# A change to a kernel

A Trainium2 kernel in raw Bass. Each change is traced through the code before it is run; then its result is given, and at the end why.

## The inputs

From the reference program:

~~~python
kernel_name = 'mk_vit_tower_cls_d1_tok_img768_r4_8ad60f'
~~~

The reference program's inputs, by name, type and shape:

~~~text
x: float32 [64, 3, 224, 224]
cls_tok: float32 [1, 1, 192]
L0_tok_W: float32 [192, 768]
L0_tok_b: float32 [192]
L0_attn_W_in: float32 [192, 768]
L0_attn_conv_w: float32 [4, 384, 384]
L0_attn_conv_b: float32 [384]
L0_attn_W_x: float32 [384, 32]
L0_attn_W_dt: float32 [384, 384]
L0_attn_b_dt: float32 [384]
L0_attn_A_log: float32 [384, 16]
L0_attn_D: float32 [384]
L0_attn_W_out: float32 [384, 192]
L0_attn_gamma: float32 [192]
L0_attn_beta: float32 [192]
L0_ffn_switch_w: float32 [192, 8]
L0_ffn_switch_b: float32 [8]
L0_ffn_w1: float32 [8, 192, 768]
L0_ffn_b1: float32 [8, 768]
L0_ffn_w2: float32 [8, 768, 192]
L0_ffn_b2: float32 [8, 192]
~~~

## The kernel

This version passes the check below. Parts that the changes do not touch are left out, as marked.

~~~python
from contextlib import ExitStack
import concourse.bass as bass
from concourse import mybir
F32 = mybir.dt.float32
I32 = mybir.dt.int32
BF16 = mybir.dt.bfloat16
U32 = mybir.dt.uint32
ALU = mybir.AluOpType
ACT = mybir.ActivationFunctionType
AX = mybir.AxisListType
ds = bass.ds
P = 128
IMAGES = 64
PAIRS = IMAGES // 2
PATCHES = 196
L = PATCHES + 1
TOK = IMAGES * L
N2 = 2 * L
H0 = 99
HSTEP = L - H0
DIM = 192
DLO = DIM - P
PD = 768
KP = PD // P
INNER = 384
MB = INNER // P
NS = 16
LEAD = 3
TAPS = 4
E = 8
FF = 768
KF = FF // P
CAP = int(1.25 * TOK / E)
COLS = 2 * IMAGES
TS = 256
TILES = TOK // TS + E
SLOTS = TILES * TS
GRING = 4
FULL = TILES // GRING * GRING
SC = SLOTS // P
NOBODY = 1 << 15
BISECT = 29
EPS = 1e-5
SP = 4
NG = NS // SP
NQ = P // 32
UNITS = MB * NG
BUFS = 6
LAG = 3
REP = 16 * SP
DDU = 16 * MB * NQ
PIECES = (0, 2, 3)
POOL0 = 5
POOL_SET = 8 + 2 * GRING
ARENA = 43800
W_HI = FF + FF // 2
W_DOWN = KF * DIM
def need(eng, sem, count):
    if not isinstance(count, int) or count > 0:
        eng.wait_ge(sem, count)
def build(nc, x, cls_tok, tok_w, tok_b, w_inx, w_zlo, w_zhi, conv_w, conv_b, w_x, w_dt, b_dt, a_log, d_skip, w_out, gamma,
          beta, sw_w, sw_b, w_pack, b2, out):
    rows_dram = nc.dram_tensor("rows_scratch", (TOK, 2 * DIM), F32, kind="Internal").ap()
    slot_dram = nc.dram_tensor("slot_scratch", (SLOTS, 1), I32, kind="Internal").ap()
    gate_dram = nc.dram_tensor("gate_scratch", (TOK, 2), F32, kind="Internal").ap()
    ddu_dram = nc.dram_tensor("delta_du_scratch", (2, MB, 32, 2, NQ, N2), F32, kind="Internal").ap()
    with ExitStack() as ctx:
        def sb(name, shape, dt=F32):
            return ctx.enter_context(nc.sbuf_tensor(name, shape, dt))
        def sem(name):
            return ctx.enter_context(nc.semaphore(name))
# ... lines 72 to 97 left out
        def carve(parts, *shape):
            n = 1
            for k in shape:
                n *= k
            v = arena[0:parts, at[0]:at[0] + n]
            at[0] += n + n % 2
            if len(shape) == 2:
                v = v.rearrange("p (a b) -> p a b", a=shape[0])
            elif len(shape) == 3:
                v = v.rearrange("p (a b c) -> p a b c", a=shape[0], b=shape[1])
            elif len(shape) == 4:
                v = v.rearrange("p (a b c d) -> p a b c d", a=shape[0], b=shape[1], c=shape[2])
            return v
# ... lines 111 to 117 left out
        spv = carve(P, MB, N2)
        spe = carve(P, MB, N2)
        ddu = carve(P, MB, 2, N2)
        delta, du = ddu[:, :, 0, :], ddu[:, :, 1, :]
        rep = [carve(P, 2, NQ, N2) for _ in range(MB)]
        bcf = carve(P, N2)
        c_rep = [carve(P, NG, N2) for _ in range(2)]
        bc3 = [carve(P, L).bitcast(BF16) for _ in range(2)]
        y = carve(P, MB, N2)
        hb_at = at[0]
        hb = [carve(P, NQ, N2) for _ in range(BUFS)]
        rows = [carve(H0, 4, 2 * DIM) for _ in range(2)]
        h2_lo = carve(P, 4, H0)
        h2_hi = carve(P, 4, H0)
        st1, st2, st3 = (carve(H0, 4, 6) for _ in range(3))
        mv1, mv2, mv3 = (carve(H0, 4, 2) for _ in range(3))
        rs1, rs2, rs3 = (carve(H0, 4) for _ in range(3))
        nb1, nb2, nb3 = (carve(H0, 4) for _ in range(3))
        raw_taps = arena[:, hb_at:hb_at + TAPS * MB * INNER].rearrange("p (t k n) -> p t k n", t=TAPS, k=MB)
        raw_win = y.rearrange("p a b -> p (a b)")[:, 0:MB * DIM].rearrange("p (k n) -> p k n", k=MB)
        a_end = at[0]
        at[0] = 0
        ex = carve(H0, COLS, E)
        oh = carve(H0, E, COLS)
        member = carve(H0, E, COLS)
        place = carve(H0, E, COLS)
        sel = carve(H0, E, COLS)
        tot = carve(H0, E, COLS)
# ... lines 146 to 157 left out
        before = carve(H0, H0)
# ... lines 159 to 184 left out
        banks = ctx.enter_context(nc.psum_tensor("banks", [P, 8 * 512], F32))
        pb = [banks[:, 512 * i:512 * (i + 1)] for i in range(8)]
        decay = [banks[:, 1024 * i + 512 - N2:1024 * i + 512 + N2] for i in range(2)]
        ps_b, ps_y = pb[4:6]
# ... lines 189 to 220 left out
        s_bc3 = sem("bc_parts_ready")
        s_bb = sem("b_spread")
        s_cb = sem("c_spread")
        s_spa = sem("softplus_abs")
        s_spe = sem("softplus_exp")
        s_spt = sem("softplus_rounded")
        s_spc = sem("softplus_rest")
        s_spl = sem("softplus_ln")
        s_spd = sem("softplus_sum")
        s_delta = sem("delta_ready")
        s_du = sem("du_ready")
        s_a = sem("decay_ready")
        s_bx = sem("bx_ready")
        s_scan = sem("scan_done")
        s_mulp = sem("hc_by_gpsimd_ready")
        s_cc = sem("c_copied")
        s_pow = [sem(f"deviation_ready{i}") for i in range(3)]
        s_var = [sem(f"variance_ready{i}") for i in range(3)]
        s_ddu = sem("delta_du_stored")
        s_rep = [sem(f"delta_du_spread{m}") for m in range(MB)]
        s_oev = sem("out_product_copied")
        s_dx = sem("skip_product_done")
        s_onorm = sem("out_normalised")
        s_ysum = sem("state_sum_done")
        s_yev = sem("y_ready")
        s_opmm = sem("out_product_done")
# ... lines 247 to 259 left out
        s_lgmm = sem("logits_product_done")
# ... lines 261 to 289 left out
        s_put = [sem(f"tile_rows_stored{i}") for i in range(2)]
        CLEAR = 5
        CONSTS = 20
        BC, DT, Z = MB, MB + 1, 2 * MB + 1
        OUT, BT, ROUTE = 3, 20, 22
        TOKS, FT, CS = (10, 11), (16, 17), (14, 15, 18, 19)
        K_OF = (0, 1, 2, 5, 6, 7, 8, 9, 12, 13)
        def kbank(k, odd):
            return ps_k2[(k + odd) % 2]
        def hidden_part(g, f):
            r = g % 2
            if f < 4:
                return ps_hid[r][f % 2][:, f // 2 * TS:(f // 2 + 1) * TS]
            return ps_last[f - 4][:, r * TS:(r + 1) * TS]
        block = ctx.enter_context(nc.Block())
        @block.sync
        def _(sp):
            for dst, src in (
                (wtok[:, :, :], tok_w), (wz_lo[:, :], w_zlo), (wz_hi[0:DLO, :], w_zhi), (wdt[:, :, :], w_dt),
# ... lines 309 to 319 left out
            def load_patches(n):
                need(sp, s_tokmm, 2 * n)
                sp.dma_start(patches[:, :, :, 1:L], x[ds(n, 1)].rearrange("o p k b n -> (o p) k b n")
                             if not isinstance(n, int) else x[n]).then_inc(s_patch, 16)
            def store_rows(n, r):
                sp.wait_ge(s_rows, n + 1)
                t = rows_dram[ds(n * N2, N2), :].rearrange("(b t) d -> t b d", b=2)
                v = rows[r].rearrange("p (b f) d -> p b f d", f=2)
                sp.dma_start(t[0:H0], v[:, :, 0, :]).then_inc(s_stored[r], 16)
                sp.dma_start(t[H0:L], v[1:H0, :, 1, :]).then_inc(s_stored[r], 16)
            def store_ddu(n, r):
                sp.wait_ge(s_du, n + 1)
                for m in range(MB):
                    for q in range(NQ):
                        sp.dma_start(ddu_dram[r, m, :, :, q, :], ddu[q * 32:(q + 1) * 32, m]).then_inc(s_ddu, 16)
                sp.wait_ge(s_ddu, DDU * (n + 1))
                sp.wait_ge(s_clsrow, 16)
            def load_rep(n, r, m):
                need(sp, s_scan, 2 * UNITS * (n - 1) + 2 * NG * (m + 1))
                for j in range(SP):
                    sp.dma_start(rep[m][j * 32:(j + 1) * 32], ddu_dram[r, m]).then_inc(s_rep[m], 16)
            def body(i, r, front, tok):
                if tok:
                    load_patches(i + 2)
                load_rep(i, r, 2)
                if front:
                    store_ddu(i + 1, 1 - r)
                    load_rep(i + 1, 1 - r, 0)
                    load_rep(i + 1, 1 - r, 1)
                if not isinstance(i, int) or i >= 1:
                    store_rows(i - 1, 1 - r)
# ... lines 351 to 368 left out
            def load_expert(k, g):
                need(sp, s_m2, k - GRING + 1)
                need(sp, s_mbias, k - GRING + 1)
                e = sp.value_load(tile_ex[0:1, ds(k, 1)], min_val=0, max_val=E - 1)
                sp.dma_start(wp[g], w_pack[ds(e, 1)].rearrange("o p n -> (o p) n")).then_inc(s_w[g], 16)
                sp.dma_start(b2r[g], b2[ds(e, 1), :].rearrange("o n -> (o n)").partition_broadcast(P)).then_inc(s_w[g], 16)
# ... lines 375 to 377 left out
            def gates_out():
                sp.wait_ge(s_gate, 1)
                g = gate_dram.rearrange("(b t) w -> t b w", t=L)
                v = gates.rearrange("p (b f) w -> p b f w", f=2)
                sp.dma_start(g[0:H0], v[:, :, 0, :]).then_inc(s_gated, 16)
                sp.dma_start(g[H0:L], v[1:H0, :, 1, :]).then_inc(s_gated, 16)
# ... lines 384 to 394 left out
        def _(pool):
# ... lines 396 to 401 left out
            def rstd(n, which):
                s_mv, mv, rs, nb, s_out, s_applied = ((s_mv1, mv1, rs1, nb1, s_rs1, s_hn), (s_mv2, mv2, rs2, nb2, s_rs2, s_onorm),
                                                      (s_mv3, mv3, rs3, nb3, s_rs3, s_rows))[which - 1]
                need(pool, s_applied, n)
                pool.wait_ge(s_mv, n + 1)
                pool.tensor_tensor(mv[:, :, 0], mv[:, :, 0], small[0:H0, 1, :], ALU.mult)
                pool.tensor_tensor(mv[:, :, 1], mv[:, :, 1], small[0:H0, 2, :], ALU.add).then_inc(s_var[which - 1], 1)
                pool.wait_ge(s_var[which - 1], n + 1)
                pool.tensor_tensor(rs[:, :], mv[:, :, 1], small[0:H0, 0, :], ALU.pow).then_inc(s_pow[which - 1], 1)
                pool.wait_ge(s_pow[which - 1], n + 1)
                pool.tensor_tensor(nb[:, :], mv[:, :, 0], rs[:, :], ALU.mult).then_inc(s_out, 1)
            def times_c(n, r, u):
                pool.wait_ge(s_scan, 2 * (UNITS * n + u + 1))
                pool.wait_ge(s_cc, NG * n + u % NG + 1)
                v = hb[u % BUFS]
                pool.tensor_tensor(v[:, :, :], v[:, :, :], c_rep[r][:, u % NG].unsqueeze(1).to_broadcast([P, NQ, N2]),
                                   ALU.mult).then_inc(s_mulp, 1)
            def rest_bc(n, r):
                pool.wait_ge(s_gev, 10 * n + BC + 1)
                pool.tensor_tensor(bcf, bcf, bc3[r], ALU.subtract).then_inc(s_bcrest, 1)
            def fill_rows(n, r):
                pool.wait_ge(s_h, 2 * (n + 1))
                need(pool, s_stored[r], 16 * (n - r))
                pool.tensor_tensor(rows[r][:, :, 0:DIM], h[r][:, :, :], bet[:, :].unsqueeze(1).to_broadcast([H0, 4, DIM]),
                                   ALU.add).then_inc(s_hbeta, 1)
            def apply_gamma(n):
                pool.wait_ge(s_onorm, n + 1)
                pool.tensor_tensor(ob[:, :, :], ob[:, :, :], gam[:, :].unsqueeze(1).to_broadcast([H0, 4, DIM]),
                                   ALU.mult).then_inc(s_gam, 1)
            def add_residual(n, r):
                pool.wait_ge(s_gam, n + 1)
                pool.wait_ge(s_hbeta, n + 1)
                pool.tensor_tensor(rows[r][:, :, 0:DIM], rows[r][:, :, 0:DIM], ob[:, :, :], ALU.add).then_inc(s_h2, 1)
            def softplus_rest(n):
                pool.wait_ge(s_spe, n + 1)
                pool.tensor_tensor(spv[:, :, :], spv[:, :, :], spe[:, :, :], ALU.add).then_inc(s_spd, 1)
                pool.wait_ge(s_spd, n + 1)
                pool.wait_ge(s_spt, n + 1)
                pool.tensor_tensor(spv[:, :, :], spv[:, :, :], delta[:, :, :], ALU.subtract).then_inc(s_spc, 1)
            def make_delta(n, r):
                pool.wait_ge(s_spl, n + 1)
                pool.wait_ge(s_spc, n + 1)
                pool.tensor_tensor(delta[:, :, :], spv[:, :, :], du[:, :, :], ALU.add).then_inc(s_delta, 1)
                pool.wait_ge(s_delta, n + 1)
                pool.tensor_tensor(du[:, :, :], delta[:, :, :], xz[r][:, 0:MB, :], ALU.mult).then_inc(s_du, 1)
            def body(i, r, front, tokens):
                back = not isinstance(i, int) or i >= 1
                o = 1 - r
                n = i + 1
                for u in range(UNITS):
# ... lines 452 to 456 left out
                        rstd(i + 2, 1)
                    if u:
                        times_c(i, r, u - 1)
                    elif back:
                        times_c(i - 1, o, UNITS - 1)
                    if u == 2:
                        fill_rows(i, r)
                    if front and u == 5:
                        rest_bc(n, o)
                    if front and u == 7:
                        make_delta(n, o)
                    if back and u == 8:
                        apply_gamma(i - 1)
                        add_residual(i - 1, o)
                    if back and u == 10:
                        rstd(i - 1, 3)
            pool.wait_ge(s_pool0, POOL0)
            rstd(0, 1)
            rstd(1, 1)
# ... lines 476 to 516 left out
            def scatter(u, r):
                pool.wait_ge(s_fill, 16)
                pool.wait_ge(s_dest[r], u)
                for c in range(8):
                    pool.indirect_dma_start(
                        out=slot_dram, out_offset=bass.IndirectOffsetOnAxis(ap=sidx[r][:, c:c + 1].bitcast(U32), axis=0),
                        in_=sval[r][:, c:c + 1], in_offset=None, bounds_check=last_slot, oob_is_err=False,
                    ).then_inc(s_scat[r], 16)
# ... lines 525 to 527 left out
            def gather(g, u):
                pool.wait_ge(s_gated, 32)
                if isinstance(u, int) and u == 0:
                    pool.wait_ge(s_gidx0, g + 1)
                else:
                    pool.wait_ge(s_gidx[g], u)
                for f in range(2):
                    i = bass.IndirectOffsetOnAxis(ap=gidx[g][:, f:f + 1].bitcast(U32), axis=0)
                    pool.indirect_dma_start(out=grow[g][:, f, :], out_offset=None, in_=rows_dram, in_offset=i,
                                            bounds_check=last_token, oob_is_err=False).then_inc(s_gat[g], 16)
                    pool.indirect_dma_start(out=ggate[g][:, f, :], out_offset=None, in_=gate_dram, in_offset=i,
                                            bounds_check=last_token, oob_is_err=False).then_inc(s_gat[g], 16)
            def put(g, u):
                r = g % 2
                pool.wait_ge(s_gated, 32)
                pool.wait_ge(s_mo[g], u)
                for f in range(2):
                    pool.indirect_dma_start(
                        out=out, out_offset=bass.IndirectOffsetOnAxis(ap=pidx[r][:, f:f + 1].bitcast(U32), axis=0),
                        in_=mo[r][:, f, :], in_offset=None, bounds_check=last_token, oob_is_err=False,
                    ).then_inc(s_put[r], 16)
# ... lines 549 to 559 left out
        def _(act):
            act.wait_ge(s_const, 16 * CONSTS)
            act.activation(neg_a[:, :], neg_a[:, :], ACT.Exp).then_inc(s_nega, 1)
            act.wait_ge(s_nega, 1)
            act.activation(neg_a[:, :], neg_a[:, :], ACT.Copy, scale=-1.0).then_inc(s_nega, 1)
            def decays(n, k):
                m, g = k // (2 * NG), k // 2 % NG
                if k % (2 * NG) == 0:
                    act.wait_ge(s_rep[m], REP * (n + 1))
                need(act, s_scan, 2 * UNITS * n + k - 1)
                for f in range(2):
                    q = k % 2 * 2 + f
                    c = (m * NG + g) * NQ + q
                    d = rep[m][:, 0, q, :].rearrange("p (b t) -> p b t", b=2)[:, :, 1:L]
                    o = decay[k % 2][:, f * N2:(f + 1) * N2].rearrange("p (b t) -> p b t", b=2)[:, :, 1:L]
                    ins = act.activation(o, d, ACT.Exp, scale=neg_a[:, c:c + 1])
                ins.then_inc(s_a, 1)
            def normalise(n, dst, src, rs, nb, s_rs, s_out, cs):
                if cs[0] == 0:
                    act.wait_ge(s_rs, n + 1)
                for c in cs:
                    ins = act.activation(dst(c), src(c), ACT.Identity, scale=rs[:, c:c + 1], bias=nb[:, c:c + 1])
                if cs[-1] == 3:
                    ins.then_inc(s_out, 1)
            def front_norm(n, r):
                need(act, s_trf, 2 * n)
                normalise(n, lambda c: hn[:, c, :], lambda c: h[r][:, c, :], rs1, nb1, s_rs1, s_hn, range(4))
            def copy_out(n, o, b):
                act.wait_ge(s_opmm, 2 * n + b + 1)
                if b == 0:
                    need(act, s_h2, n)
                act.activation(ob[:, 2 * b:2 * b + 2, :].rearrange("p f d -> p (f d)"), kbank(OUT + b, o)[0:H0, 0:2 * DIM],
                               ACT.Copy).then_inc(s_oev, 1)
            def out_norm(n, cs):
                normalise(n, lambda c: ob[:, c, :], lambda c: ob[:, c, :], rs2, nb2, s_rs2, s_onorm, cs)
            def row_norm(n, r):
                need(act, s_trb, 2 * (n - 1))
                normalise(n, lambda c: rows[r][:, c, DIM:2 * DIM], lambda c: rows[r][:, c, 0:DIM], rs3, nb3, s_rs3, s_rows,
                          range(4))
            def copy_front_t(n, o, b):
                act.wait_ge(s_trf, 2 * n + b + 1)
                if b == 0:
                    need(act, s_gmm, 10 * n)
                v = kbank(FT[b], o)
                act.activation(t_lo[:, b, 1:L + 1], v[:, 0:L], ACT.Copy)
                act.activation(t_hi[0:DLO, b, 1:L + 1], v[0:DLO, L:2 * L], ACT.Copy)
                act.activation(t_hi[DLO:P, b, 0:L], v[0:DLO, L:2 * L], ACT.Copy).then_inc(s_trf_copied, 1)
            def copy_c(n, r, g):
                act.wait_ge(s_cb, NG * n + g + 1)
                need(act, s_mulp, UNITS * (n - 1))
                act.activation(c_rep[r][:, g], kbank(CS[g], 1 - r)[:, 0:N2], ACT.Copy).then_inc(s_cc, 1)
            def copy_product(n, r, t):
                act.wait_ge(s_gmm, 10 * n + t + 1)
                src = kbank(K_OF[t], 1 - r)[:, 0:N2]
                if t < BC:
                    if t == 0:
                        need(act, s_dx, MB * (n - 1))
                        need(act, s_du, n - 1)
                    ins = act.activation(xz[r][:, t, :], src, ACT.Identity, bias=cb[:, t:t + 1])
                elif t == BC:
                    need(act, s_cb, NG * (n - 1))
                    need(act, s_bb, UNITS * (n - 1))
                    need(act, s_bc3, n)
                    act.activation(bcf, src, ACT.Copy)
                    ins = act.activation(bc3[r], src, ACT.Copy)
                elif t < Z:
                    m = t - DT
                    if m == 0:
                        need(act, s_delta, n)
                    act.activation(spv[:, m, :], src, ACT.Relu, bias=bdt[:, m:m + 1])
                    ins = act.activation(spe[:, m, :], src, ACT.Abs, bias=bdt[:, m:m + 1])
                else:
                    if t == Z:
                        need(act, s_yev, MB * (n - 1))
                    ins = act.activation(xz[r][:, MB + t - Z, :], src, ACT.Copy)
                ins.then_inc(s_gev, 1)
            def middle_bc(n, r):
                act.wait_ge(s_bcrest, n + 1)
                act.activation(bc3[r][DLO:P], bcf[DLO:P], ACT.Copy).then_inc(s_bcmid, 1)
            def silu_x(n, r):
                act.wait_ge(s_gev, 10 * n + BC)
                act.activation(xz[r][:, 0:MB, :], xz[r][:, 0:MB, :], ACT.Silu).then_inc(s_x, 1)
            def silu_z(n, r):
                act.wait_ge(s_gev, 10 * (n + 1))
                act.activation(xz[r][:, MB:2 * MB, :], xz[r][:, MB:2 * MB, :], ACT.Silu).then_inc(s_z, 1)
            def softplus_exp(n):
                act.wait_ge(s_gev, 10 * n + Z)
                act.activation(spe[:, :, :], spe[:, :, :], ACT.Exp, scale=-1.0).then_inc(s_spe, 1)
            def softplus_ln(n):
                act.wait_ge(s_spe, n + 1)
                need(act, s_ddu, DDU * n)
                act.activation(du[:, :, :], spe[:, :, :], ACT.Ln, bias=1.0).then_inc(s_spl, 1)
            def copy_back_t(n, o, b):
                act.wait_ge(s_trb, 2 * n + b + 1)
                if b == 0:
                    need(act, s_lgmm, n)
                v = kbank(BT + b, o)
                act.activation(h2_lo[:, 2 * b:2 * b + 2, :], v[:, 0:2 * H0], ACT.Copy)
                act.activation(h2_hi[0:DLO, 2 * b:2 * b + 2, :], v[0:DLO, 2 * H0:4 * H0], ACT.Copy).then_inc(s_trb_copied, 1)
            def body(i, r, front, tokens):
                back = not isinstance(i, int) or i >= 1
                o = 1 - r
                n = i + 1
                for k in range(2 * UNITS):
                    decays(i, k)
                    if front:
                        for t in {3: (0,), 5: (1,), 7: (2,), 10: (BC,), 11: (DT,), 12: (DT + 1,), 13: (DT + 2,),
                                  14: (Z,), 17: (Z + 1,), 18: (Z + 2,)}.get(k, ()):
                            copy_product(n, o, t)
                        if k == 7:
                            silu_x(n, o)
                    if k == 7:
                        silu_z(i, r)
                    if back and k in (8, 9):
                        copy_out(i - 1, r, k - 8)
# ... lines 675 to 702 left out
            for t in range(10):
# ... lines 704 to 708 left out
                if t == Z - 1:
                    softplus_exp(0)
                    softplus_ln(0)
            for g in range(NG):
                copy_c(0, 0, g)
            front_norm(1, 1)
# ... lines 715 to 719 left out
                body(i, 0, True, True)
                body(i + 1, 1, True, True)
            body(PAIRS - 2, 0, True, False)
            body(PAIRS - 1, 1, False, False)
            n = PAIRS - 1
            copy_out(n, 0, 0)
            copy_out(n, 0, 1)
            out_norm(n, range(4))
            row_norm(n, 1)
            copy_back_t(n, 0, 0)
            copy_back_t(n, 0, 1)
            act.wait_ge(s_exin, 1)
            act.activation(ex, ex, ACT.Exp).then_inc(s_exout, 1)
            def batch(t, r):
                need(act, s_scat[r], 16 * 8 * ((t - r) // 2) if isinstance(t, int) else 64 * (t - r))
                act.activation(sidx[r], desti[:, ds(t * 8, 8)], ACT.Copy)
                act.activation(sval[r], ids[:, ds(t * 8, 8)], ACT.Copy).then_inc(s_dest[r], 1)
            act.wait_ge(s_desti, 1)
            batch(0, 0)
# ... lines 739 to 742 left out
            def tile_copies(k, g):
                act.wait_ge(s_mtr, k + 1)
                need(act, s_m1, k - 1)
                act.activation(g_t[g % 2][:, 0, :], ps_t[:, 0:TS], ACT.Copy)
                act.activation(g_t[g % 2][0:DLO, 1, :], ps_t[0:DLO, TS:2 * TS], ACT.Copy)
                act.activation(g_t[g % 2][DLO:P, 1, :], ps_t[0:DLO, TS:2 * TS], ACT.Copy).then_inc(s_mtc, 1)
            def gelus(k, g):
                b1 = wp[g][:, W_HI + W_DOWN:]
                act.wait_ge(s_m1, k + 1)
                need(act, s_m2, k - 1)
                for f in range(KF):
                    act.activation(hid[g % 2][:, f, :], hidden_part(g, f), ACT.Gelu, bias=b1[:, f:f + 1]).then_inc(s_hid, 1)
            def turn(k, g, copies=True, hidden=True):
                if copies:
                    tile_copies(k + 2, (g + 2) % GRING)
                if hidden:
                    gelus(k + 1, (g + 1) % GRING)
# ... lines 760 to 770 left out
        def _(pe):
# ... lines 772 to 781 left out
            VPROD = n
            def tok(n, o, b):
                if b == 0:
                    pe.wait_ge(s_patch, 16 * (n + 1))
                v = kbank(TOKS[b], o)
                for f in range(2):
                    for c in range(KP):
                        mm = pe.matmul(v[0:H0, f * DIM:(f + 1) * DIM], patches[:, c, b, f * HSTEP:f * HSTEP + H0],
                                       wtok[:, c, :], start=(c == 0), stop=(c == KP - 1))
                mm.then_inc(s_tokmm, 1)
            def front_t(n, o, b):
                pe.wait_ge(s_hn, n + 1)
                v = kbank(FT[b], o)
                for f in (1, 0):
                    c = f * HSTEP
                    pe.transpose(v[:, c:c + H0], hn[:, 2 * b + f, 0:P], ident[0:H0, 0:H0])
                    mm = pe.transpose(v[0:DLO, L + c:L + c + H0], hn[:, 2 * b + f, P:DIM], ident[0:H0, 0:H0])
                mm.then_inc(s_trf, 1)
            def conv(n, r, t):
                v = kbank(K_OF[t], 1 - r)
                c = slice(t * P, (t + 1) * P)
                pe.wait_ge(s_trf_copied, 2 * (n + 1))
                for k in range(TAPS):
                    pe.matmul(v[:, 0:N2], v_lo[:, k, c], t_lo[:, :, k:k + L], start=(k == 0), stop=False)
                for k in range(2):
                    mm = pe.matmul(v[:, 0:N2], v_hi[:, k, c], t_hi[:, :, 2 * k:2 * k + L], start=False, stop=(k == 1))
                mm.then_inc(s_gmm, 1)
            def bc(n, r):
                v = kbank(K_OF[BC], 1 - r)
                pe.wait_ge(s_x, n + 1)
                for k in range(MB):
                    mm = pe.matmul(v[:, 0:N2], wx[:, k].rearrange("p c n -> p (c n)"), xz[r][:, k, :], start=(k == 0),
                                   stop=(k == MB - 1))
                mm.then_inc(s_gmm, 1)
            def dt(n, r, t):
                v = kbank(K_OF[t], 1 - r)
                c = slice((t - DT) * P, (t - DT + 1) * P)
                for k in range(MB):
                    mm = pe.matmul(v[:, 0:N2], wdt[:, k, c], xz[r][:, k, :], start=(k == 0), stop=(k == MB - 1))
                mm.then_inc(s_gmm, 1)
            def z(n, r, t):
                v = kbank(K_OF[t], 1 - r)
                c = slice((t - Z) * P, (t - Z + 1) * P)
                pe.matmul(v[:, 0:N2], wz_lo[:, c], t_lo[:, :, 1:L + 1], start=True, stop=False)
                pe.matmul(v[:, 0:N2], wz_hi[:, c], t_hi[:, :, 1:L + 1], start=False, stop=True).then_inc(s_gmm, 1)
            def spread_b(n, r, u):
                if u == 0:
                    pe.wait_ge(s_bc3, n + 1)
                need(pe, s_bx, UNITS * n + u)
                pe.matmul(ps_b[:, 0:N2], pick[:, u % NG, :], bc3[r], start=True, stop=True).then_inc(s_bb, 1)
            def spread_c(n, r, g):
                pe.wait_ge(s_bc3, n + 1)
                pe.matmul(kbank(CS[g], 1 - r)[:, 0:N2], pick[:, NG + g, :], bc3[r], start=True, stop=True).then_inc(s_cb, 1)
            def state_sum(n, r, u):
                m, g = u // NG, u % NG
                if g == 0:
                    need(pe, s_yev, MB * n + m)
                    pe.wait_ge(s_x, n + 1)
                    pe.matmul(ps_y[:, 0:N2], skip[:, m, :], xz[r][:, m, :], start=True, stop=False,
                              skip_group_check=True).then_inc(s_dx, 1)
                pe.wait_ge(s_mulp, UNITS * n + u + 1)
                for q in range(NQ):
                    mm = pe.matmul(ps_y[q * 32:(q + 1) * 32, 0:N2], gather_q[:, :], hb[u % BUFS][:, q, :], start=False,
                                   stop=(g == NG - 1), skip_group_check=True)
                mm.then_inc(s_ysum, 1)
            def out_product(n, o, b):
                if b == 0:
                    pe.wait_ge(s_yev, MB * (n + 1))
                v = kbank(OUT + b, o)
                for f in range(2):
                    c = b * L + f * HSTEP
                    for k in range(MB):
                        mm = pe.matmul(v[0:H0, f * DIM:(f + 1) * DIM], y[:, k, c:c + H0], wout[:, k, :], start=(k == 0),
                                       stop=(k == MB - 1))
                mm.then_inc(s_opmm, 1)
            def back_t(n, r, o, b):
                pe.wait_ge(s_rows, n + 1)
                v = kbank(BT + b, o)
                for f in range(2):
                    src = rows[r][:, 2 * b + f, DIM:2 * DIM]
                    pe.transpose(v[:, f * H0:(f + 1) * H0], src[:, 0:P], ident[0:H0, 0:H0])
                    mm = pe.transpose(v[0:DLO, (2 + f) * H0:(3 + f) * H0], src[:, P:DIM], ident[0:H0, 0:H0])
                mm.then_inc(s_trb, 1)
            def router(n, o):
                pe.wait_ge(s_trb_copied, 2 * (n + 1))
                for c in range(4):
                    v = kbank(ROUTE, o)[0:H0, c * E:(c + 1) * E]
                    pe.matmul(v, h2_lo[:, c, :], sww_lo[:, :], start=True, stop=False)
                    mm = pe.matmul(v, h2_hi[:, c, :], sww_hi[:, :], start=False, stop=True)
                mm.then_inc(s_lgmm, 1)
            def body(i, r, front, tokens):
                back = not isinstance(i, int) or i >= 1
                o = 1 - r
                n = i + 1
                for u in range(UNITS):
                    if u + 1 < UNITS:
                        spread_b(i, r, u + 1)
                    elif front:
                        spread_b(n, o, 0)
                    if u >= LAG:
                        state_sum(i, r, u - LAG)
                    elif back:
                        state_sum(i - 1, o, UNITS + u - LAG)
                    if front and u == 0:
                        need(pe, s_cc, NG * (i + 1))
                        need(pe, s_trb_copied, 2 * (i - 1))
                        conv(n, o, 0)
# ... lines 889 to 894 left out
                    if back and u == 3:
                        if front:
                            pe.wait_ge(s_gev, 10 * n + 2)
                        else:
                            pe.wait_ge(s_cc, NG * n)
                            pe.wait_ge(s_lg, i - 1)
                        out_product(i - 1, r, 0)
# ... lines 902 to 939 left out
                    if tokens and u == 10:
                        pe.wait_ge(s_cc, NG * n + 1)
                        front_t(i + 2, r, 0)
                        pe.wait_ge(s_cc, NG * n + 2)
                        front_t(i + 2, r, 1)
                    if front and u == 11:
                        if tokens:
                            pe.wait_ge(s_trf_copied, 2 * (i + 2) + 1)
                        else:
                            pe.wait_ge(s_cc, NG * n + 1)
                        spread_c(n, o, 2)
                        if tokens:
                            pe.wait_ge(s_trf_copied, 2 * (i + 3))
                        else:
                            pe.wait_ge(s_cc, NG * n + 2)
                        spread_c(n, o, 3)
                    if back and u == 11:
                        if front:
                            pe.wait_ge(s_cc, NG * n + 3)
                        else:
                            pe.wait_ge(s_oev, 2 * i)
                        back_t(i - 1, o, r, 0)
                        if front:
                            pe.wait_ge(s_cc, NG * n + 4)
                        back_t(i - 1, o, r, 1)
                        router(i - 1, r)
# ... lines 966 to 1020 left out
            def rank(src):
                for half in range(2):
                    v = src.rearrange("p e c -> p (e c)")[:, half * 512:(half + 1) * 512]
                    pe.matmul(ps_k[half][0:H0, :], before, v, start=True, stop=True)
                    mm = pe.matmul(ps_g[half][0:H0, :], every, v, start=True, stop=True)
                mm.then_inc(s_ranked, 1)
# ... lines 1027 to 1037 left out
            def tile_t(k, g):
                pe.wait_ge(s_gat[g], 64 * ((k - g) // GRING + 1) if isinstance(k, int) else 64 // GRING * (k - g) + 64)
                need(pe, s_mtc, k)
                for f in range(2):
                    pe.transpose(ps_t[:, f * P:(f + 1) * P], grow[g][:, f, DIM:DIM + P], ident[:, :])
                    mm = pe.transpose(ps_t[0:DLO, TS + f * P:TS + (f + 1) * P], grow[g][:, f, DIM + P:2 * DIM], ident[:, :])
                mm.then_inc(s_mtr, 1)
            def hidden(k, g):
                pe.wait_ge(s_w[g], 32 * ((k - g) // GRING + 1) if isinstance(k, int) else 32 // GRING * (k - g) + 32)
                pe.wait_ge(s_mtc, k + 1)
                need(pe, s_hid, KF * (k - 1))
# ... lines 1049 to 1060 left out
            def expert_out(k, g):
                w2 = wp[g][:, W_HI:W_HI + W_DOWN].rearrange("p (f d) -> p f d", f=KF)
                need(pe, s_mbias, k)
                for f in range(2):
                    for c in range(KF):
                        if f == 0:
                            pe.wait_ge(s_hid, KF * k + c + 1)
                        mm = pe.matmul(ps_out[:, f * DIM:(f + 1) * DIM], hid[g % 2][:, c, f * P:(f + 1) * P], w2[:, c, :],
                                       start=(c == 0), stop=(c == KF - 1))
                mm.then_inc(s_m2, 1)
            pe.wait_ge(s_gate, 1)
            def turn(k, g, nxt=True, after=True):
                if nxt:
                    hidden(k + 1, (g + 1) % GRING)
                if after:
                    tile_t(k + 2, (g + 2) % GRING)
                expert_out(k, g)
# ... lines 1078 to 1088 left out
        def _(dve):
# ... lines 1090 to 1121 left out
            def embed(n, r, b):
                if b == 0:
                    need(dve, s_hbeta, n - 1)
                dve.wait_ge(s_tokmm, 2 * n + b + 1)
                dve.tensor_tensor(h[r][:, 2 * b:2 * b + 2, :], kbank(TOKS[b], r)[0:H0, 0:2 * DIM].rearrange(
                    "p (f d) -> p f d", f=2), tok_bias[:, :, :], ALU.add).then_inc(s_h, 1)
            def stats(n, src, st, mv, s_in, count, s_rs, s_st, s_mv):
                need(dve, s_rs, n)
                dve.wait_ge(s_in, count)
                for c in range(4):
                    ins = dve.bn_stats(st[:, c, :], src(c))
                ins.then_inc(s_st, 1)
                dve.wait_ge(s_clsrow, 16)
                dve.wait_ge(s_st, n + 1)
                for c in range(4):
                    ins = dve.bn_aggr(mv[:, c, :], st[:, c, :])
                ins.then_inc(s_mv, 1)
            def front_stats(n, r):
                stats(n, lambda c: h[r][:, c, :], st1, mv1, s_h, 2 * (n + 1), s_rs1, s_st1, s_mv1)
            def bx(n, u):
                m = u // NG
                if u % NG == 0:
                    dve.wait_ge(s_rep[m], REP * (n + 1))
                dve.wait_ge(s_bb, UNITS * n + u + 1)
                need(dve, s_ysum, UNITS * n + u - BUFS + 1)
                dve.tensor_tensor(hb[u % BUFS][:, :, :], rep[m][:, 1],
                                  ps_b[:, 0:N2].unsqueeze(1).to_broadcast([P, NQ, N2]), ALU.mult).then_inc(s_bx, 1)
            def scan(n, k):
                dve.wait_ge(s_a, 2 * UNITS * n + k + 1)
                if k % 2 == 0:
                    dve.wait_ge(s_bx, UNITS * n + k // 2 + 1)
                v = hb[k // 2 % BUFS].rearrange("p q t -> p (q t)")[:, k % 2 * 2 * N2:(k % 2 + 1) * 2 * N2]
                dve.tensor_tensor_scan(v, decay[k % 2], v, 0.0, ALU.mult, ALU.add).then_inc(s_scan, 1)
            def last_bc(n, r):
                v = slice(P - 2 * NS, P)
                dve.wait_ge(s_bcmid, n + 1)
                dve.tensor_tensor(bc3[r][v], bcf[v], bc3[r][v], ALU.subtract).then_inc(s_bc3, 1)
            def take_y(n, r, m):
                dve.wait_ge(s_ysum, UNITS * n + NG * (m + 1))
                if m == 0:
                    dve.wait_ge(s_z, n + 1)
                    need(dve, s_opmm, 2 * n)
                dve.tensor_tensor(y[:, m, :], xz[r][:, MB + m, :], ps_y[:, 0:N2], ALU.mult).then_inc(s_yev, 1)
            def out_stats(n):
                stats(n, lambda c: ob[:, c, :], st2, mv2, s_oev, 2 * (n + 1), s_rs2, s_st2, s_mv2)
            def row_stats(n, r):
                stats(n, lambda c: rows[r][:, c, 0:DIM], st3, mv3, s_h2, n + 1, s_rs3, s_st3, s_mv3)
            def take_logits(n, o):
                dve.wait_ge(s_lgmm, n + 1)
                dve.tensor_tensor(logits[:, ds(4 * n, 4), :], kbank(ROUTE, o)[0:H0, 0:4 * E].rearrange(
                    "p (c e) -> p c e", c=4), swb[:, :].unsqueeze(1).to_broadcast([H0, 4, E]), ALU.add).then_inc(s_lg, 1)
            def softplus_t(n):
                dve.wait_ge(s_spe, n + 1)
                need(dve, s_ddu, DDU * n)
                dve.tensor_scalar(delta[:, :, :], spe[:, :, :], 1.0, -1.0, ALU.add, ALU.add).then_inc(s_spt, 1)
            def body(i, r, front, tokens):
                back = not isinstance(i, int) or i >= 1
                o = 1 - r
                for k in range(2 * UNITS):
                    if k % 2 == 0:
                        bx(i, k // 2)
                    scan(i, k)
                    if k == 0 and (not isinstance(i, int) or i >= 2):
                        take_logits(i - 2, o)
                    if back:
                        if k == 5:
                            take_y(i - 1, o, 2)
                        if k == 9:
                            out_stats(i - 1)
# ... lines 1191 to 1226 left out
            def link(ins):
                steps[0] += 1
                ins.then_inc(s_d, 1)
                dve.wait_ge(s_d, steps[0])
            def by_column(v):
                return v.unsqueeze(1).to_broadcast([H0, E, COLS])
            def by_expert(v):
                return v.unsqueeze(2).to_broadcast([H0, E, COLS])
            def last(v):
                return v.unsqueeze(2).to_broadcast([H0, COLS, E])
            dve.wait_ge(s_stored[0], 16 * PAIRS)
# ... lines 1238 to 1240 left out
            link(dve.tensor_reduce(exv, logits[:, :, :], AX.X, ALU.max))
            dve.tensor_tensor(ex, logits[:, :, :], last(exv), ALU.subtract).then_inc(s_exin, 1)
            dve.wait_ge(s_exout, 1)
            link(dve.tensor_reduce(exv, ex, AX.X, ALU.max))
# ... lines 1245 to 1252 left out
            link(dve.tensor_tensor(oh, oh, by_column(valid), ALU.mult))
            dve.tensor_tensor(member, oh, by_column(prob), ALU.mult).then_inc(s_ohr, 1)
            def ranks(times):
                dve.wait_ge(s_ranked, times)
# ... lines 1257 to 1303 left out
            PER = 5
            def halve(t):
                c = [base + PER * t]
                def chain(ins):
                    c[0] = c[0] + 1
                    ins.then_inc(s_d, 1)
                    dve.wait_ge(s_d, c[0])
# ... lines 1311 to 1329 left out
            link(dve.tensor_tensor(sel, member, by_expert(lo_t), ALU.is_equal))
            dve.tensor_tensor(sel, sel, oh, ALU.mult).then_inc(s_tie, 1)
            ranks(2)
            link(dve.tensor_tensor(place, place, by_expert(room), ALU.is_lt))
# ... lines 1334 to 1338 left out
            link(dve.tensor_scalar(vmax, vmax, -1.0, 1.0, ALU.mult, ALU.add))
            dve.tensor_tensor(gates[:, :, 1], prob, vmax, ALU.mult).then_inc(s_gate, 1)
            def gather_ids(k, g):
                if isinstance(k, int) and k < GRING:
                    done = s_gidx0
                else:
                    done = s_gidx[g]
                    dve.wait_ge(s_mtr, k - GRING + 1)
                dve.tensor_copy(gidx[g], slot_id[:, ds(2 * k, 2)]).then_inc(done, 1)
            def kept_input(k, g, r):
                dve.wait_ge(s_gat[g], 64 * ((k - g) // GRING + 1) if isinstance(k, int) else 64 // GRING * (k - g) + 64)
                for f in range(2):
                    ins = dve.scalar_tensor_tensor(out=mt[r][:, f, :], in0=grow[g][:, f, DIM:2 * DIM],
                                                   scalar=ggate[g][:, f, 1:2], in1=grow[g][:, f, 0:DIM], op0=ALU.mult,
                                                   op1=ALU.add)
                ins.then_inc(s_keepx, 1)
            def finish(k, g, r):
                need(dve, s_put[r], 32 * ((k - r) // 2) if isinstance(k, int) else 16 * (k - r))
                dve.tensor_copy(pidx[r], gidx[g])
                dve.wait_ge(s_w[g], 32 * ((k - g) // GRING + 1) if isinstance(k, int) else 32 // GRING * (k - g) + 32)
                dve.wait_ge(s_m2, k + 1)
                dve.tensor_tensor(mo[r], ps_out[:, 0:2 * DIM].rearrange("p (f d) -> p f d", f=2),
                                  b2r[g].unsqueeze(1).to_broadcast([P, 2, DIM]), ALU.add).then_inc(s_mbias, 1)
                dve.wait_ge(s_mbias, k + 1)
                dve.wait_ge(s_keepx, k + 1)
# ... lines 1364 to 1370 left out
            def tile(k, g, more):
                kept_input(k, g, g % 2)
                finish(k, g, g % 2)
                if more:
                    gather_ids(k + GRING, g)
# ... lines 1376 to 1382 left out
def kernel(x, cls_tok, L0_tok_W, L0_tok_b, L0_attn_W_in, L0_attn_conv_w, L0_attn_conv_b, L0_attn_W_x, L0_attn_W_dt,
# ... lines 1384 to 1389 left out
    def blocks(w, k):
        return a(w).reshape(k, P, -1).transpose(1, 0, 2)
    def column(v, k):
        return a(v).reshape(k, P).T
# ... lines 1394 to 1429 left out
    args = [nc.dram_tensor(k, v.shape, F32, kind="ExternalInput").ap() for k, v in arrays.items()]
    out = nc.dram_tensor("out_tokens", (TOK, DIM), F32, kind="ExternalOutput").ap()
# ... lines 1432 to 1435 left out
~~~

## The check

Each version is built for the chip and then run in the instruction-level simulator with its race detector on. The run must end, and the outputs must be finite and agree with the reference within bounds. A version can fail by a data race, a semaphore race, a deadlock, NaN or inf, wrong values, a read of memory that it has not written, or a refusal by the build. The simulator fills memory that was never written with NaN and refuses most reads of bytes that still belong to an earlier tile.

## Change 1, to the kernel above

~~~diff
--- before.py
+++ after.py
@@ -47,6 +47,9 @@
 UNITS = MB * NG
 BUFS = 6
 LAG = 3
+KEEP = 1
+BY_POOL = 2 * NG + KEEP
+BXS = UNITS - 1
 REP = 16 * SP
 DDU = 16 * MB * NQ
 PIECES = (0, 2, 3)
@@ -133,6 +136,7 @@
         mv1, mv2, mv3 = (carve(H0, 4, 2) for _ in range(3))
         rs1, rs2, rs3 = (carve(H0, 4) for _ in range(3))
         nb1, nb2, nb3 = (carve(H0, 4) for _ in range(3))
+        b_keep = h2_lo.rearrange("p c t -> p (c t)")[:, 0:N2]
         raw_taps = arena[:, hb_at:hb_at + TAPS * MB * INNER].rearrange("p (t k n) -> p t k n", t=TAPS, k=MB)
         raw_win = y.rearrange("p a b -> p (a b)")[:, 0:MB * DIM].rearrange("p (k n) -> p k n", k=MB)
         a_end = at[0]
@@ -231,6 +235,8 @@
         s_du = sem("du_ready")
         s_a = sem("decay_ready")
         s_bx = sem("bx_ready")
+        s_bxp = sem("bx_by_gpsimd_ready")
+        s_bkeep = sem("b_kept")
         s_scan = sem("scan_done")
         s_mulp = sem("hc_by_gpsimd_ready")
         s_cc = sem("c_copied")
@@ -296,6 +302,8 @@
         K_OF = (0, 1, 2, 5, 6, 7, 8, 9, 12, 13)
         def kbank(k, odd):
             return ps_k2[(k + odd) % 2]
+        def bx_count(n, u):
+            return BXS * n + u - (u > BY_POOL)
         def hidden_part(g, f):
             r = g % 2
             if f < 4:
@@ -416,6 +424,13 @@
                 v = hb[u % BUFS]
                 pool.tensor_tensor(v[:, :, :], v[:, :, :], c_rep[r][:, u % NG].unsqueeze(1).to_broadcast([P, NQ, N2]),
                                    ALU.mult).then_inc(s_mulp, 1)
+            def bx_pool(n):
+                u = BY_POOL
+                pool.wait_ge(s_rep[u // NG], REP * (n + 1))
+                pool.wait_ge(s_bkeep, n + 1)
+                pool.wait_ge(s_ysum, UNITS * n + u - BUFS + 1)
+                pool.tensor_tensor(hb[u % BUFS][:, :, :], rep[u // NG][:, 1], b_keep.unsqueeze(1).to_broadcast([P, NQ, N2]),
+                                   ALU.mult).then_inc(s_bxp, 1)
             def rest_bc(n, r):
                 pool.wait_ge(s_gev, 10 * n + BC + 1)
                 pool.tensor_tensor(bcf, bcf, bc3[r], ALU.subtract).then_inc(s_bcrest, 1)
@@ -463,6 +478,8 @@
                         fill_rows(i, r)
                     if front and u == 5:
                         rest_bc(n, o)
+                    if u == BY_POOL - 3:
+                        bx_pool(i)
                     if front and u == 7:
                         make_delta(n, o)
                     if back and u == 8:
@@ -608,6 +625,10 @@
                 act.wait_ge(s_cb, NG * n + g + 1)
                 need(act, s_mulp, UNITS * (n - 1))
                 act.activation(c_rep[r][:, g], kbank(CS[g], 1 - r)[:, 0:N2], ACT.Copy).then_inc(s_cc, 1)
+            def keep_b(n):
+                act.wait_ge(s_bb, bx_count(n, KEEP) + 1)
+                need(act, s_lgmm, n - 1)
+                act.activation(b_keep, ps_b[:, 0:N2], ACT.Copy).then_inc(s_bkeep, 1)
             def copy_product(n, r, t):
                 act.wait_ge(s_gmm, 10 * n + t + 1)
                 src = kbank(K_OF[t], 1 - r)[:, 0:N2]
@@ -618,7 +639,7 @@
                     ins = act.activation(xz[r][:, t, :], src, ACT.Identity, bias=cb[:, t:t + 1])
                 elif t == BC:
                     need(act, s_cb, NG * (n - 1))
-                    need(act, s_bb, UNITS * (n - 1))
+                    need(act, s_bb, BXS * (n - 1))
                     need(act, s_bc3, n)
                     act.activation(bcf, src, ACT.Copy)
                     ins = act.activation(bc3[r], src, ACT.Copy)
@@ -649,10 +670,11 @@
                 act.wait_ge(s_spe, n + 1)
                 need(act, s_ddu, DDU * n)
                 act.activation(du[:, :, :], spe[:, :, :], ACT.Ln, bias=1.0).then_inc(s_spl, 1)
-            def copy_back_t(n, o, b):
+            def copy_back_t(n, o, b, last=None):
                 act.wait_ge(s_trb, 2 * n + b + 1)
                 if b == 0:
                     need(act, s_lgmm, n)
+                    need(act, s_bxp, n + 2 if last is None else last)
                 v = kbank(BT + b, o)
                 act.activation(h2_lo[:, 2 * b:2 * b + 2, :], v[:, 0:2 * H0], ACT.Copy)
                 act.activation(h2_hi[0:DLO, 2 * b:2 * b + 2, :], v[0:DLO, 2 * H0:4 * H0], ACT.Copy).then_inc(s_trb_copied, 1)
@@ -662,6 +684,8 @@
                 n = i + 1
                 for k in range(2 * UNITS):
                     decays(i, k)
+                    if k == 2 * KEEP:
+                        keep_b(i)
                     if front:
                         for t in {3: (0,), 5: (1,), 7: (2,), 10: (BC,), 11: (DT,), 12: (DT + 1,), 13: (DT + 2,),
                                   14: (Z,), 17: (Z + 1,), 18: (Z + 2,)}.get(k, ()):
@@ -726,7 +750,7 @@
             copy_out(n, 0, 1)
             out_norm(n, range(4))
             row_norm(n, 1)
-            copy_back_t(n, 0, 0)
+            copy_back_t(n, 0, 0, PAIRS)
             copy_back_t(n, 0, 1)
             act.wait_ge(s_exin, 1)
             act.activation(ex, ex, ACT.Exp).then_inc(s_exout, 1)
@@ -827,7 +851,9 @@
             def spread_b(n, r, u):
                 if u == 0:
                     pe.wait_ge(s_bc3, n + 1)
-                need(pe, s_bx, UNITS * n + u)
+                need(pe, s_bx, bx_count(n, u))
+                if u == KEEP + 1:
+                    pe.wait_ge(s_bkeep, n + 1)
                 pe.matmul(ps_b[:, 0:N2], pick[:, u % NG, :], bc3[r], start=True, stop=True).then_inc(s_bb, 1)
             def spread_c(n, r, g):
                 pe.wait_ge(s_bc3, n + 1)
@@ -875,7 +901,8 @@
                 n = i + 1
                 for u in range(UNITS):
                     if u + 1 < UNITS:
-                        spread_b(i, r, u + 1)
+                        if u + 1 != BY_POOL:
+                            spread_b(i, r, u + 1)
                     elif front:
                         spread_b(n, o, 0)
                     if u >= LAG:
@@ -1142,14 +1169,16 @@
                 m = u // NG
                 if u % NG == 0:
                     dve.wait_ge(s_rep[m], REP * (n + 1))
-                dve.wait_ge(s_bb, UNITS * n + u + 1)
+                dve.wait_ge(s_bb, bx_count(n, u) + 1)
                 need(dve, s_ysum, UNITS * n + u - BUFS + 1)
                 dve.tensor_tensor(hb[u % BUFS][:, :, :], rep[m][:, 1],
                                   ps_b[:, 0:N2].unsqueeze(1).to_broadcast([P, NQ, N2]), ALU.mult).then_inc(s_bx, 1)
             def scan(n, k):
                 dve.wait_ge(s_a, 2 * UNITS * n + k + 1)
-                if k % 2 == 0:
-                    dve.wait_ge(s_bx, UNITS * n + k // 2 + 1)
+                if k == 2 * BY_POOL:
+                    dve.wait_ge(s_bxp, n + 1)
+                elif k % 2 == 0:
+                    dve.wait_ge(s_bx, bx_count(n, k // 2) + 1)
                 v = hb[k // 2 % BUFS].rearrange("p q t -> p (q t)")[:, k % 2 * 2 * N2:(k % 2 + 1) * 2 * N2]
                 dve.tensor_tensor_scan(v, decay[k % 2], v, 0.0, ALU.mult, ALU.add).then_inc(s_scan, 1)
             def last_bc(n, r):
@@ -1178,7 +1207,7 @@
                 back = not isinstance(i, int) or i >= 1
                 o = 1 - r
                 for k in range(2 * UNITS):
-                    if k % 2 == 0:
+                    if k % 2 == 0 and k != 2 * BY_POOL:
                         bx(i, k // 2)
                     scan(i, k)
                     if k == 0 and (not isinstance(i, int) or i >= 2):
~~~

### Trace

1. Hunks in order.
- Constants: `KEEP = 1`, `BY_POOL = 2 * NG + KEEP` = 9, `BXS = UNITS - 1` = 11 (`UNITS` = 3·4 = 12).
- `b_keep`: a view of `h2_lo`, [128, 394] fp32 out of 4·99 = 396 columns.
- New semaphores `s_bxp` and `s_bkeep`, and helper `bx_count(n, u)`.
- Pool: `bx_pool`, called at u = 6. It reads `rep[2][:, 1]` and `b_keep`, and writes `hb[3]`.
- ACT: `keep_b` reads `ps_b` and writes `b_keep`, called at k = 2. `copy_product` waits `BXS * (n - 1)`. `copy_back_t` gains a wait on `s_bxp`, with `last` = 32 in the tail.
- PE: `spread_b` uses new counts and waits on `s_bkeep` at u = 2; the spread for unit 9 is skipped.
- DVE: `bx` and `scan` use new counts, `bx(9)` is removed, and scan 18 waits on `s_bxp`.

2. Do the kept B rows match unit 9? PE selects `pick[:, u % NG, :]`, and 9 % 4 = 1 = `KEEP` % 4. Unit 9 has m = 2, so `rep[u // NG]` is `rep[2]`, the operand that DVE used. The values agree.

3. Do the counts hold? For n = 0, the spreads are u = 0..8, 10, 11, which is 11 increments of `s_bb`.
- `bx(0)` waits 1, `bx(8)` waits 9, `bx(10)` waits 0+10−1+1 = 10, and `bx(11)` waits 11.
- `spread_b(10)` waits `s_bx` ≥ 9, which is the completion of `bx(8)`, the last DVE reader of `ps_b`.
- The next pair's `spread_b(1, 0)` waits 11. A middle pair n = 15 gives 165 + the same offsets; n = 31 ends at 352.
- Scan 16 waits 11n+9, scan 18 waits `s_bxp` ≥ n+1, scan 20 waits 11n+10, and scan 22 waits 11n+11.
- `copy_product` at `BC` reuses the `bc3[r]` of pair n−2, whose spreads end at 11(n−1).

4. Is `hb[3]` free when Pool writes it? `bx_pool` waits `s_ysum` ≥ 12n + 9 − 6 + 1 = 12n+4, the completion of `state_sum(3)`. That waited for `times_c(3)`, which waited for the scans of unit 3. Scan 18 follows `s_bxp`. The next occupant, unit 3 of pair n+1, waits `s_ysum` ≥ 12(n+1)−2 = 12n+10, which covers `state_sum(9)`. The slot is ordered both ways.

5. Is `rep[2]` protected for the new Pool reader? It is loaded before the read by `s_rep[2]` ≥ 64(n+1). The reload waits `s_scan` ≥ 24n+24 for pair n+1, and scan 18 of pair n waited for `s_bxp`. The reload is therefore behind Pool's read.

6. Can `b_keep` be overwritten too early?
- In body i, `copy_back_t(i - 1, ...)` waits `s_bxp` ≥ i+1, which covers `bx_pool(i)`. The exact call is in the left-out part of `body`. The printed PE `back_t(i - 1, ...)` sits at u = 11 and the printed tail has only pair 31, so pair 30 belongs to body 31, where the wait is 32.
- The tail passes `PAIRS` = 32, where n+2 would be 33 and never reached. That wait can be met.
- `keep_b(i)` waits `s_lgmm` ≥ i−1, the completion of `router(i-2)`, the last reader of `h2_lo`.
- For pair 1 that count is 0 and skipped. The prior `bx_pool(0)` read is covered instead by `decays(1, 2)`, which waits `s_scan` ≥ 25, past scan 18 of pair 0.
- All 396 columns are rewritten by the two back copies before the router reads them.

7. Is there a cycle? `keep_b` needs `spread_b(1)`, which PE issues first at u = 0. `spread_b(2)` at PE u = 1 needs `s_bkeep`, and ACT reaches it at k = 2 needing only scan 0 through `decays`. `bx_pool` needs `state_sum(3)`, at PE u = 6, behind `spread_b(7)`, which needs `bx(6)`; that precedes scan 12 and needs only `state_sum(0)`. Pool has already passed `times_c(3)` at u = 4. `make_delta` comes later, at u = 7. The printed waits form no cycle.

8. Are the new operands legal? Pool touches only SBUF: `hb`, `rep`, `b_keep`. ACT may read PSUM. `b_keep` is written on all 128 partitions by `keep_b` before Pool's read, through `s_bkeep` ≥ n+1.

9. Who else accesses `ps_b` during `keep_b`? `ps_b` is `pb[4]`, one whole bank, read on 128 partitions.
- PE side: `spread_b(2)` waits both `s_bx` ≥ 11n+2 and `s_bkeep` ≥ n+1, so no write meets a read.
- ACT waits `act.wait_ge(s_bb, bx_count(n, KEEP) + 1)`, which is 11n+2.
- DVE `bx(n, 1)` waits the same value, 11n+2, plus a `s_ysum` count.

Does any wait put one reader behind the other? `keep_b` does not wait on the `s_bx` increment of unit 1. `bx(n, 1)` does not wait on `s_bkeep`. The `s_lgmm` wait concerns an old router, and the preceding `decays(n, 2)` only reaches scan 0. DVE meets `bx(1)` after scan 1, and scan 1 needs only `decays(n, 1)`. So the two reads are unordered in every pair, 0 through 31.

10. Does a pair of reads matter? The Trainium skill on PSUM says two different engines on one bank × quadrant at once raise `PSUM_COLLISION`, ScalarE read with VectorE read included, and colliding readers mostly return wrong data. Guarding is required by bank. Here both reads cover bank 4 in all four quadrants.

Are they close in time? After scan 0, ACT runs two activations and then `keep_b`, while DVE runs the 788-column scan 1 and then the 1576-element `bx(1)`. The windows can readily overlap.

11. Does the printed code order such readers elsewhere? `ps_y` is read only by DVE's `take_y`. The decay regions are written by ACT and read by DVE under `s_a` and `s_scan`, two separate banks each. Each printed `kbank` product has one reader. Before the change `ps_b` had only DVE as reader, so the ACT read is a new kind of access. The checker's treatment of two reads is not printed, which leaves real room for a pass.

12. Weighing. The counts, slot reuse, the `h2_lo` alias and the tail wait all close. What remains is the ACT read of `ps_b` in `keep_b` against DVE's `bx(n, 1)`, released by the same `s_bb` value with nothing between them. It first appears in pair 0, before any value depending on unit 9. The forecast is a PSUM bank conflict reported as a race, at moderate confidence.

Verdict before the run: it fails with a data race (chance of passing: 45 in 100).

### Result

The version failed with a data race.

~~~text
PsumBankConflict: PSUM bank conflict (core 0): Activation READ(banks) and the earlier DVE READ(banks) both use PSUM bank 4, partitions 0-31, and nothing orders them: the earlier instruction is DVE instruction #53 and engine Activation is only synchronized with DVE instructions through #51.
Prior Instruction I-6265 : DVE TensorTensor wait:S[b_spread]>=2 out=[dt.float32@arena_set+31848:[[43800, 128], [1, 1576]]] in=[dt.float32@arena_set+17268:[[43800, 128], [1, 1576]], dt.float32@banks_set+2048:[[4096, 128], [0, 4], [1, 394]]] op=AluOpType.mult  update:S[bx_ready]++1
Current Instruction I-1727 : ACT Activation wait:S[b_spread]>=2 out=[dt.float32@arena_set+42800:[[43800, 128], [1, 394]]] in=[dt.float32@banks_set+2048:[[4096, 128], [1, 394]], 0, 1, 0] func=ActivationFunctionType.Copy  update:S[b_kept]++1
~~~

## Trying a fix

Step 9 found it: `keep_b` (I-1727) and `bx(0, 1)` (I-6265, DVE #53) both read `ps_b`, bank 4, after `b_spread` >= 2. ACT is synchronized only through DVE #51. `keep_b` must wait for that product's `s_bx`; `spread_b(2)` already waits for both readers.

~~~diff
--- before.py
+++ after.py
@@ -628,4 +628,5 @@
             def keep_b(n):
                 act.wait_ge(s_bb, bx_count(n, KEEP) + 1)
+                act.wait_ge(s_bx, bx_count(n, KEEP) + 1)
                 need(act, s_lgmm, n - 1)
                 act.activation(b_keep, ps_b[:, 0:N2], ACT.Copy).then_inc(s_bkeep, 1)
~~~

The new wait is for 11n+2, the completion of `bx(n, 1)`, so the two reads follow each other in every pair. `bx(n, 1)` needs only scans 0 and 1, whose decays ACT issued earlier, so the printed code forms no cycle. The next increment of `s_bx` needs `spread_b(2)`, which waits for `s_bkeep`, so the wait races with nothing. Left-out lines that use the old counts remain the main risk, a modest one. Chance of passing: 86 in 100.

The patched version passed the check.

The run confirms that ordering the two reads was enough for the check; the patched version was not run on a chip. The patch cures the fault and gives up the overlap of `keep_b` with `bx(n, 1)`. The forecast's "needs only scans 0 and 1" is false: `bx(n, 1)` also waits `s_bb` ≥ 11n+2 and, from pair 1, `s_ysum` ≥ 12n−4. Its "must" is too strict: a wait of `bx(n, 1)` for `s_bkeep` would order the two reads as well, by the printed waits. Its worry about old counts in left-out lines was a guess.

## Why change 1 failed

The rule that decides the case comes from the message and from the Trainium skill on PSUM: reads by ScalarE and VectorE in one bank and quadrant at once raise `PSUM_COLLISION` and mostly return wrong data. Before the change, the printed code read `ps_b` from DVE alone, so the waits between PE and DVE were enough. On a chip the fault would occur whenever the two reads meet in the bank; this was not run.

The trace in hindsight. Step 9 decided the case and holds. Step 10 supplied the rule that reads against reads collide, which holds too, but its "Guarding is required by bank" is too strict: accesses in different quadrants of one bank do not collide. Step 7 says "only" twice where more waits exist: to pass `keep_b`, ACT also needs `s_bb` ≥ 11n+2, `s_rep[0]` for `decays(n, 0)` and, from pair 2, `s_lgmm`, and `bx(6)` also waits `s_bb` ≥ 11n+7. The counts recompute: `s_bb` ends pair 0 at 11 and pair 31 at 352, `decays(1, 2)` waits 25, and `hb[3]` is released at 12n+4. The result settles the doubt in step 11: the checker does object to two unordered reads of one bank. Step 6 rested partly on left-out lines of `body` for where `copy_back_t` is called. The overlap in time in step 10 was an estimate, not run. The patched version passed, so the check found no second fault behind the first.

To carry over. When a change gives a quadrant of a PSUM bank a second reading engine, check that a wait orders the two readers against each other, not only each against the PE writes; a shared wait on the producer's semaphore releases both at once.
